# Graph neural network forward pass with edge-weighted dense matrix aggregation

A Trainium2 kernel in raw Bass, and a series of changes to it. Each change is traced through the code, then its result is given.

The kernel first turns the edge list into dense matrices in DRAM. For each chunk of eight edge tiles, PE and DVE find and sum repeated edges, and Pool adds the results into `in_mat` and `out_mat` by indirect DMA. After the last chunk it adds the summed attributes, ten tiles at a time, into the five `sum_tab` tables in the same way. Later passes stream pieces of these matrices, or of the float16 `count_mat`, through SBUF slots in `ring`: SP issues the loads, PE multiplies them with node features into PSUM, and ACT and DVE split operands into high and low parts and evacuate results. Each engine runs its own instruction stream. All ordering between streams, and between a DMA and its readers, comes from explicit semaphore waits on cumulative counts.

## The inputs

The reference program's inputs, by name, type and shape:

~~~text
x: float32 [3125, 256]
src: int32 [50000]
dst: int32 [50000]
edge_attr_64: float32 [50000, 64]
edge_weight: float32 [50000]
edge_weight_n2: float32 [50000]
L0_gnn_gamma: float32 [256]
L0_gnn_beta: float32 [256]
L0_gnn_W_in: float32 [256, 256]
L0_gnn_b_in: float32 [256]
L0_gnn_W_out: float32 [256, 256]
L0_gnn_b_out: float32 [256]
L0_gnn_W_x2i: float32 [512, 512]
L0_gnn_b_x2i: float32 [512]
L0_gnn_W_h2h: float32 [256, 512]
L1_gnn_Wl: float32 [3, 256, 256]
L1_gnn_bl: float32 [3, 256]
L1_gnn_Wr: float32 [3, 256, 256]
L1_gnn_We: float32 [3, 256, 64]
L1_gnn_be: float32 [3, 256]
L2_gnn_W_pre: float32 [256, 256]
L2_gnn_b_pre: float32 [256]
L2_gnn_W1: float32 [256, 256]
L2_gnn_b1: float32 [256]
L2_gnn_W2: float32 [256, 256]
L2_gnn_b2: float32 [256]
L2_gnn_W_post: float32 [256, 256]
L2_gnn_b_post: float32 [256]
L3_gnn_W: float32 [256, 256]
L3_gnn_b: float32 [256]
L3_gnn_gamma: float32 [256]
L3_gnn_beta: float32 [256]
~~~

## The kernel

This version passes the check below. Parts that the changes do not touch are left out, as marked.

~~~python
import math
from contextlib import ExitStack
import concourse.bass as bass
from concourse import mybir
F32 = mybir.dt.float32
F16 = mybir.dt.float16
BF16 = mybir.dt.bfloat16
I32 = mybir.dt.int32
U32 = mybir.dt.uint32
ALU = mybir.AluOpType
ACT = mybir.ActivationFunctionType
AX = mybir.AxisListType
P = 125
EPS = 1e-5
WIDE = 4
EC = 8
QUAD = 4
PIECES = 5
SUMS = 5
SC = 10
EXACT = 2048
def places(events):
    return {e: n + 1 for n, e in enumerate(events)}
def build_gnn(nc, x, src, dst, edge_attr, edge_w, edge_w2, gamma0, beta0, W_in, b_in, W_out, b_out, W_x2i, b_x2i,
              W_h2h, Wl, bl, Wr, We, be, W_pre, b_pre, W1, b1, W2, b2, W_post, b_post, W3, b3, gamma3, beta3, out):
    N, D = x.shape
    NT = N // P
    E, EA = edge_attr.shape
    ET = E // P
    CH = ET // EC
    AW = EA + 1
    COLS = WIDE * P
    LAYERS = Wl.shape[0]
    HALVES = D // 128
    RANGES = [(r * WIDE, min(WIDE, NT - r * WIDE)) for r in range(-(-NT // WIDE))]
    NR = len(RANGES)
    ROWS = NT // PIECES
    ZERO, REPEAT = 1000, 6
    SLAB = 128 * ZERO * REPEAT
    CELLS = -(-(N * N + QUAD * P) // SLAB) * SLAB
    in_mat = nc.dram_tensor("in_mat", [CELLS, 2], F32, kind="Internal").ap()
    out_mat = nc.dram_tensor("out_mat", [CELLS, 1], F32, kind="Internal").ap()
    count_mat = nc.dram_tensor("count_mat", [N, N], F16, kind="Internal").ap()
    sum_tab = [nc.dram_tensor(f"sum_tab{q}", [N + P, AW], F32, kind="Internal").ap() for q in range(SUMS)]
    attr_val = nc.dram_tensor("attr_val", [P, ET * AW], F32, kind="Internal").ap()
    sums_T = nc.dram_tensor("sums_T", [AW, N], F32, kind="Internal").ap()
    deg_rows = nc.dram_tensor("deg_rows", [2, N], F32, kind="Internal").ap()
    STEPS = [(0, r, m) for r in range(NR) for m in ("in", "out")] + [(p, r, "count") for p in range(1, 7) for r in range(NR)]
    LAST_OF = {}
    for m, (p, r, _) in enumerate(STEPS):
        LAST_OF[p, r] = m
    EPI = [(p, r) for p in range(7) for r in range(NR)]
    OUTS = {0: ["O"], 1: ["O"], 2: ["O"], 3: ["O", "O2"], 4: ["O"], 5: ["O", "O2"], 6: []}
    TRS = {0: ["T"], 1: ["T"], 2: ["T"], 3: ["T", "T2"], 4: [], 5: ["T2"], 6: []}
    TR_AT = places(["w%d" % i for i in range(2 * LAYERS + LAYERS)] + [("feat", t) for t in range(NT)]
                   + ["peak", "peak2"] + [(0, r, "T") for r in range(NR)] + [("sums", r) for r in range(NR)] + ["deg", "most"]
                   + [e for q in range(1, 7) for e in (["W_pre", "fold"] if q == 2 else []) + ([("M", q, 0), ("M", q, 1)] if q > 1 else [])
                      + [(p, r, s) for p, r in EPI if p == q for s in TRS[p]]] + [("F", t) for t in range(NT)])
    OUT_AT = places(["mean", "var"] + [("feat", t) for t in range(NT)]
                    + [(p, r, s, k) for p, r in EPI for s in OUTS[p] for k in range(RANGES[r][1])])
    NORM = [(p, r) for p, r in EPI if p in (0, 3, 5)]
    GATE_AT = places([(p, r, k) for p, r in NORM for k in range(RANGES[r][1])])
    NORM_AT = places(NORM + [("F", t) for t in range(NT)])
    NAT_AT = places([("feat", t) for t in range(NT)]
                    + [(p, r, k) for p, r in EPI if 1 <= p <= 5 for k in range(RANGES[r][1])])
    AGR_AT = places([(p, r) for p, r in EPI if p >= 4])
    LOAD = {}
    for wide in (False, True):
        landed = [0] * PIECES
        for m, (p, _, _) in enumerate(STEPS):
            for j in range(PIECES):
                n = m * PIECES + j
                s = n % 2 if p == 0 or wide else j
                if p:
                    landed[s] += 16
                LOAD[wide, m, j] = (s, landed[s])
    ROW_AT = {}
    rows_landed = [0, 0]
    for m, (p, _, _) in enumerate(STEPS):
        if p:
            rows_landed[m % 2] += 32 if p <= LAYERS else 16
            ROW_AT[m] = rows_landed[m % 2]
    with ExitStack() as ctx:
        def sb(name, shape, dt=F32):
            return ctx.enter_context(nc.sbuf_tensor(name, shape, dt))
        def sem(name):
            return ctx.enter_context(nc.semaphore(name))
        psum = ctx.enter_context(nc.psum_tensor("psum", [128, 8, 512], F32))
        X = sb("X", [128, NT * D])
        B = [sb(f"B{i}", [128, NT * D]) for i in range(3)]
# ... lines 91 to 95 left out
        wl1 = sb("wl1", [128, LAYERS * 4 * D])
        wE = sb("wE", [AW, LAYERS * D])
        brow = sb("brow", [96, 2 * D])
        ident = sb("ident", [128, 128])
# ... lines 100 to 105 left out
        CHUNK_STEPS = 7
# ... lines 107 to 124 left out
        def tiny(n, parts=P):
            so[0] += n
            return small[0:parts, so[0] - n:so[0]]
# ... lines 128 to 143 left out
        ROOM = 2.0 ** -max(0, math.ceil(math.log2(2 * E / 65504)))
# ... lines 145 to 153 left out
        def carve(n):
            ro[0] += n
            return ring[0:P, ro[0] - n:ro[0]]
# ... lines 157 to 198 left out
        def row_slots(m, j):
            r = STEPS[m][1]
            one = 2 * COLS if r < NR - 1 else 2 * RANGES[r][1] * P
            base = LOAD[False, m, j][0] * 2 * ROWS * COLS
            return ring[0:P, base:base + ROWS * one].rearrange("p (t x) -> p t x", t=ROWS)
        def slot(m, j, wide=False):
            p, r, what = STEPS[m]
            s, w = LOAD[wide, m, j][0], RANGES[r][1] * P
            if p and wide:
                a = ring[0:P, s * 2 * ROWS * COLS:s * 2 * ROWS * COLS + 2 * ROWS * w]
                return a.rearrange("p (t n c) -> p t n c", t=ROWS, c=2)
            if p == 0:
                a = row_slots(m, j)
                return a.rearrange("p t (n c) -> p t n c", c=2)[:, :, 0:w] if what == "in" else a[:, :, 0:w]
            base = s * ROWS * COLS
            return ring[0:P, base:base + ROWS * COLS].bitcast(F16)[:, 0:ROWS * w].rearrange("p (t n) -> p t n", t=ROWS)
        def split_slot(m, j):
            p, r, what = STEPS[m]
            w, a = RANGES[r][1] * P, row_slots(m, j)
            if what == "in":
                return a.bitcast(F16).rearrange("p t (n c) -> p t n c", c=4)[:, :, 0:w, 0:2]
            half = a.shape[2] // 2
            return a[:, :, half:half + w].bitcast(F16).rearrange("p t (c n) -> p t n c", c=2)
# ... lines 222 to 226 left out
        S = {n: sem(n) for n in names}
# ... lines 228 to 277 left out
        def ahead(work, m, j):
            n = m * PIECES + j
            for k in ([0, 1] if n == 0 else [n + 1]):
                if n < 2 * NR * PIECES and k < 2 * NR * PIECES:
                    work(*divmod(k, PIECES))
        SRC = {1: Xn, 2: Bn[0], 3: Bn[1], 4: Bn[0], 5: Bn[1], 6: Bn[0]}
        block = ctx.enter_context(nc.Block())
        Z_IN, Z_OUT = 2 * CELLS // SLAB, CELLS // SLAB
        @block.sync
        def _(sp):
# ... lines 288 to 300 left out
            for q in (0, 32, 64):
                row = lambda b: brow[q + b:q + b + 1, 0:D]
                for a, v in ((row(0), b_in), (brow[q:q + 1, D:2 * D], b_out), (brow[q + 1:q + 2, :], b_x2i),
                             (row(2), bl[0]), (row(3), bl[1]), (row(4), bl[2]), (row(5), b_post)):
                    sp.dma_start(a, r1(v)).then_inc(S["w_in"], 16)
            sp.dma_start(wE[EA:AW, :], be.rearrange("(a l) d -> a (l d)", a=1)).then_inc(S["w_in"], 16)
            def chunk(c, h, first):
                if not first:
                    sp.wait_ge(S["sums_done"], c - 1)
                sp.dma_start(attr[h][:, :, 0:EA], edge_attr_v[:, bass.ds(EC * c, EC), :]).then_inc(attr_in[h], 16)
            sp.wait_ge(S["prep"], 3)
            for h in range(2):
# ... lines 313 to 316 left out
            def load_tables():
                for q in range(SUMS):
                    sp.wait_ge(sc_done[q], 16 * ET // SUMS)
                for q in range(SUMS):
                    sp.dma_start(tab[q], sum_tab[q][0:N, :].rearrange("(t p) a -> p t a", p=P)).then_inc(S["tab_in"], 16)
            def piece(m, j, wide):
                p, r, what = STEPS[m]
                t0, nt = RANGES[r]
                c0, w = t0 * P, nt * P
                if (m, j) == (0, 0):
                    sp.wait_ge(S["in_done"], 16 * ET)
                    sp.wait_ge(S["out_sc_done"], 16 * ET)
                    for h in range(2):
                        sp.wait_ge(attr_stored[h], 8 * CH)
                if p and j == 0:
                    if m >= 2 and STEPS[m - 2][0] >= 1:
                        sp.wait_ge(S["agg_ready"], m - 1)
                        sp.wait_ge(S["piece_used"], (m - 1) * PIECES)
                    row = 0 if p <= LAYERS else 1
                    sp.dma_start(scale_row(m, w), deg_rows[row:row + 1, c0:c0 + w].to_broadcast([128, w])).then_inc(rows_in[m % 2], 16)
                    if p <= LAYERS:
                        sp.dma_start(sums_row(m, w), sums_T[:, c0:c0 + w]).then_inc(rows_in[m % 2], 16)
                n = m * PIECES + j
                to = slot(m, j, wide)
                if p == 0:
                    view = in_v if what == "in" else out_v
                    for i_ in range(ROWS):
                        if n >= 2:
                            if i_ < ROWS - 1:
                                sp.wait_ge(S["row_used"], (n - 2) * (ROWS - 1) + i_ + 1)
                            else:
                                sp.wait_ge(S["piece_used"], n - 1)
                        if what == "in":
                            a, cc, ww = to[:, i_].rearrange("p n c -> p (n c)"), 2 * c0, 2 * w
                        else:
                            a, cc, ww = to[:, i_], c0, w
                        sp.dma_start(a, view[:, j * ROWS + i_, cc:cc + ww]).then_inc(row_in[(n % 2) * ROWS + i_], 16)
                    return
                back = 2 if wide else PIECES
                if not ((p, r) == (1, 0) and j < back):
                    sp.wait_ge(S["piece_used"], n - back + 1)
                view = in_v if wide else count_v
                if wide:
                    to, c0, w = to.rearrange("p t n c -> p t (n c)"), 2 * c0, 2 * w
                sp.dma_start(to, view[:, j * ROWS:(j + 1) * ROWS, c0:c0 + w]).then_inc(load_in[LOAD[wide, m, j][0]], 16)
            def degrees():
                load_tables()
                for c in range(2):
                    sp.wait_ge(count_stored[c], 16 * ((NR * PIECES + 1 - c) // 2))
                sp.wait_ge(S["piece_used"], 2 * NR * PIECES)
                sp.wait_ge(S["tr_read"], TR_AT["deg"])
                sp.dma_start(sums_T, sumsT_s).then_inc(S["deg_rows_out"], 16)
                for c in range(2):
                    sp.dma_start(deg_rows[c].rearrange("(t p) -> t p", p=P), degT_s[:, c, 0:P]).then_inc(S["deg_rows_out"], 16)
                sp.wait_ge(S["deg_rows_out"], 48)
                sp.wait_ge(S["out_done"], OUT_AT[0, NR - 1, "O", RANGES[-1][1] - 1])
                for a, wt in ((w_pre, W_pre), (w_1, W1), (w_2, W2), (w_post, W_post), (w_3, W3)):
                    sp.dma_start(a, wv(wt)).then_inc(S["w2_in"], 16)
            def end(wide):
                for t in range(NT):
                    sp.wait_ge(S["norm_ready"], NORM_AT["F", t])
                    sp.dma_start(out[t * P:(t + 1) * P, :], Xn[:, t]).then_inc(S["y_stored"], 16)
                sp.wait_ge(S["y_stored"], 16 * NT)
            run_schedule(sp, piece, lambda *_: None, degrees=degrees, end=end)
        @block.gpsimd
        def _(pool):
            pool.memset(ident[:, :], 0.0).then_inc(S["mask_step"], 1)
            pool.memset(upper_f, 1.0).then_inc(S["mask_step"], 1)
            pool.iota(own, pattern=[[0, 1]], base=0, channel_multiplier=1, allow_small_or_imprecise_dtypes=True).then_inc(S["masks"], 1)
            pool.wait_ge(S["mask_step"], 2)
            pool.affine_select(out=ident[:, :], in_=ident[:, :], compare_op=ALU.not_equal, fill=1.0,
                               base=0, pattern=[[-1, 128]], channel_multiplier=1).then_inc(S["masks"], 1)
            pool.affine_select(out=upper_f, in_=upper_f, compare_op=ALU.is_gt, fill=0.0,
                               base=0, pattern=[[1, P]], channel_multiplier=-1).then_inc(S["masks"], 1)
            pool.wait_ge(S["masks"], 3)
            pool.tensor_copy(upper, upper_f).then_inc(S["ident16_ready"], 1)
            pool.tensor_copy(ident16[:, :], ident[:, :]).then_inc(S["ident16_ready"], 1)
            pool.wait_ge(S["zero_in"], 16 * Z_IN)
            pool.wait_ge(S["zero_out"], 16 * Z_OUT)
            def chunk(c, h, first):
                turn = pool.to_reg(c * 5 + 5)
                done = [pool.to_reg(c * (16 * EC) + 16 * k) for k in range(0, EC, QUAD)]
                pool.wait_ge(S["masks"], 3)
                pool.wait_ge(S["at_ready"], turn)
                for quad in range(EC // QUAD):
                    for s, mat, at, v in (("in_done", in_mat, at_in, val_in[h]),
                                          ("out_sc_done", out_mat, at_out, val_out[h].unsqueeze(2))):
                        if quad or h or not first:
                            pool.wait_ge(S["masks"], 3)
                            pool.wait_ge(S[s], done[quad])
                        for k in range(QUAD * quad, QUAD * quad + QUAD):
                            pool.indirect_dma_start(out=mat, out_offset=bass.IndirectOffsetOnAxis(ap=at[h][:, k:k + 1], axis=0),
                                                    in_=v[:, k], in_offset=None, compute_op=ALU.add).then_inc(S[s], 16)
            for h in range(2):
                chunk(h, h, True)
            with pool.Fori(1, CH // 2) as i:
                for h in range(2):
                    chunk(i * 2 + h, h, False)
            for h in range(2):
                pool.wait_ge(attr_stored[h], 8 * CH)
            pool.wait_ge(S["zero_sum"], 16 * SUMS)
            pool.dma_start(sc_val[0], attr_val[:, 0:SC * AW]).then_inc(sc_in[0], 16)
            def sums(c, h, first, last):
                done = [pool.to_reg(c * (16 * SC // SUMS) + 16 * g) for g in range(SC // SUMS)]
                here, turn = pool.to_reg((c + (2 - h)) * 8), pool.to_reg(c + 1)
                pool.wait_ge(S["masks"], 3)
                pool.wait_ge(sc_in[h], here)
                pool.wait_ge(S["sc_at"], turn)
                for k in range(SC):
                    if k >= SUMS or h or not first:
                        pool.wait_ge(S["masks"], 3)
                        pool.wait_ge(sc_done[k % SUMS], done[k // SUMS])
                    pool.indirect_dma_start(out=sum_tab[k % SUMS],
                                            out_offset=bass.IndirectOffsetOnAxis(ap=at_sum_now[h][:, k:k + 1], axis=0),
                                            in_=sc_val[h][:, k * AW:(k + 1) * AW], in_offset=None,
                                            compute_op=ALU.add).then_inc(sc_done[k % SUMS], 16)
                    if k == SUMS - 1 and not last:
                        pool.dma_start(sc_val[1 - h], attr_val[:, bass.ds((c + 1) * (SC * AW), SC * AW)]).then_inc(sc_in[1 - h], 16)
                        pool.tensor_copy(at_sum_now[1 - h], at_sum[:, bass.ds((c + 1) * SC, SC)]).then_inc(S["sc_at"], 1)
            pool.tensor_copy(at_sum_now[0], at_sum[:, 0:SC]).then_inc(S["sc_at"], 1)
            for h in range(2):
                sums(h, h, True, False)
            with pool.Fori(1, ET // SC // 2 - 1) as i:
                for h in range(2):
                    sums(i * 2 + h, h, False, False)
            for h in range(2):
                sums(ET // SC - 2 + h, h, False, h == 1)
        @block.scalar
        def _(act):
            act.wait_ge(S["raw_in"], 16 * 3 * LAYERS)
            act.wait_ge(S["zeros"], 1)
            for mat, n, s in ((in_mat, Z_IN, "zero_in"), (out_mat, Z_OUT, "zero_out")):
                flat = mat.rearrange("a b -> (a b)")
                for j in range(n):
                    act.dma_start(flat[j * SLAB:(j + 1) * SLAB].rearrange("(p k a) -> p k a", p=128, k=REPEAT),
                                  zero_block.unsqueeze(1).to_broadcast([128, REPEAT, ZERO])).then_inc(S[s], 16)
            for i_, v in enumerate((b_pre, b1, b2, b3, gamma3, beta3)):
                act.dma_start(cols[:, i_, :], v.rearrange("(h p) -> p h", p=128), allow_slow_non_contiguous=True).then_inc(S["ocol"], 16)
            for i_ in range(2 * LAYERS):
                act.wait_ge(S["tr_done"], TR_AT["w%d" % i_])
                wt = (w_lT if i_ < LAYERS else w_rT)[i_ % LAYERS]
                act.activation(wt, trp[:, i_ % 2, :].rearrange("p (k n) -> p k n", k=2), ACT.Copy).then_inc(S["tr_read"], 1)
# ... lines 459 to 470 left out
            def spread(c):
                now = bass.ds(EC * c, EC)
                act.activation(cell_b, cell_in[:, now].unsqueeze(2).to_broadcast([P, EC, P]), ACT.Copy).then_inc(S["bcast"], 1)
                act.activation(dst_b, dst_f[:, now].unsqueeze(2).to_broadcast([P, EC, P]), ACT.Copy).then_inc(S["bcast"], 1)
            def chunk(c, h, first, last=False):
                if not last:
                    act.wait_ge(S["cell_T"], c + 1)
                    spread(c + 1)
                act.wait_ge(S["sums_done"], c + 1)
                if not first:
                    act.wait_ge(attr_stored[h], (c - h) * 8)
                act.activation(val_attr[h].rearrange("p (b k n) -> p b k n", b=2, k=4), sum_attr, ACT.Copy).then_inc(S["vals_ready"], 1)
                act.wait_ge(S["vals_ready"], c + 1)
                act.dma_start(attr_val[:, bass.ds(c * (EC * AW), EC * AW)], val_attr[h]).then_inc(attr_stored[h], 16)
            spread(0)
            for h in range(2):
                chunk(h, h, True)
            with act.Fori(1, CH // 2 - 1) as i:
                for h in range(2):
                    chunk(i * 2 + h, h, False)
            for h in range(2):
                chunk(CH - 2 + h, h, False, h == 1)
            def high_parts(m, j):
                p, r, what = STEPS[m]
                w, c0 = RANGES[r][1] * P, RANGES[r][0] * P
                n = m * PIECES + j
                values = slot(m, j)[:, :, :, 1] if what == "in" else slot(m, j)
                q = (m // 2) * PIECES + j
                if what == "in" and q >= 2:
                    act.wait_ge(count_stored[q % 2], 16 * (q // 2))
                    act.wait_ge(S["count_max"], q - 1)
                def landed_(i_):
                    act.wait_ge(row_in[(n % 2) * ROWS + i_], 16 * (n // 2 + 1))
                def count(i_):
                    landed_(i_)
                    act.activation(count_s[:, q % 2, i_, 0:w], slot(m, j)[:, i_, :, 0], ACT.Copy).then_inc(S["count_copied"], 1)
                for i_ in range(ROWS):
                    if what == "in":
                        for k in ((0, 1) if i_ == 0 else (i_ + 1,)):
                            if k < ROWS:
                                count(k)
                        act.wait_ge(S["count_copied"], q * ROWS + i_ + 1)
                    else:
                        landed_(i_)
                    act.activation(split_slot(m, j)[:, i_, :, 0], values[:, i_], ACT.Copy, scale=scale0[0:P, 1:2]).then_inc(S["hi_ready"], 1)
                if what == "in":
                    act.wait_ge(S["count_copied"], (q + 1) * ROWS)
                    act.dma_start(count_v[:, j * ROWS:(j + 1) * ROWS, c0:c0 + w], count_s[:, q % 2, :, 0:w]).then_inc(count_stored[q % 2], 16)
            def piece(m, j, wide):
                ahead(high_parts, m, j)
            def evac_T(p, r, s, to, col=None):
                w = RANGES[r][1] * P
                act.wait_ge(S["tr_done"], TR_AT[p, r, s])
                if col is None:
                    act.activation(to[:, :, 0:w], trp[:, :, 0:w], ACT.Copy).then_inc(S["tr_read"], 1)
                else:
                    act.activation(to[:, 0, 0:w], trp[:, 0, 0:w], ACT.Identity, bias=col[:, 0:1])
                    act.activation(to[:, 1, 0:w], trp[:, 1, 0:w], ACT.Identity, bias=col[:, 1:2]).then_inc(S["tr_read"], 1)
            def stage(p, r, s, wide):
                t0, nt = RANGES[r]
                m = LAST_OF[p, r]
                w = nt * P
                if s == "A" and p in (4, 5):
# ... lines 534 to 574 left out
            def degrees():
                for r, (t0, nt) in enumerate(RANGES):
                    act.wait_ge(S["tr_done"], TR_AT["sums", r])
                    act.activation(sumsT_s[:, t0 * P:(t0 + nt) * P], trp[0:AW, r % 2, 0:nt * P], ACT.Copy).then_inc(S["tr_read"], 1)
                act.wait_ge(S["deg_step"], SUMS)
                act.activation(root, deg, ACT.Sqrt, bias=1.0).then_inc(S["stat"], 1)
            def begin(p, wide):
# ... lines 582 to 588 left out
                if p == 1:
                    act.wait_ge(S["norm_ready"], NORM_AT[0, NR - 1])
                else:
                    act.wait_ge(S["nat_ready"], NAT_AT[p - 1, NR - 1, RANGES[-1][1] - 1])
                act.wait_ge(S["scale_ready"], p)
                act.wait_ge(S["piece_used"], (7 * (p - 1) + 14) * PIECES)
# ... lines 595 to 597 left out
            def end(wide):
# ... lines 599 to 606 left out
                def normalise(r):
                    t0, nt = RANGES[r]
                    act.wait_ge(S["last_scales"], r + 1)
                    for k in range(nt):
                        act.activation(Xn[:, t0 + k], Xn[:, t0 + k], ACT.Identity, bias=last_shift[r % 2][:, k:k + 1],
                                       scale=last_rstd[r % 2][:, k:k + 1]).then_inc(S["norm_ready"], 1)
                for r, (t0, nt) in enumerate(RANGES):
                    act.wait_ge(S["mv_ready"], len(NORM) + r + 1)
                    act.activation(last_std[r % 2][:, 0:nt], last_mv[r % 2][:, 0:nt, 1], ACT.Sqrt, bias=eps[0:P, :]).then_inc(S["std_ready"], 1)
                    if r:
# ... lines 617 to 630 left out
        def _(pe):
            pe.wait_ge(S["masks"], 3)
            pe.wait_ge(S["ident16_ready"], 2)
            pe.wait_ge(S["raw_in"], 16 * 3 * LAYERS)
# ... lines 635 to 659 left out
            for t in range(NT + 1):
# ... lines 661 to 668 left out
                if t:
# ... lines 670 to 673 left out
                    for hh in range(2):
                        pe.matmul(outp(u), hT(u)[:, hh], w_io[:, hh], start=hh == 0, stop=False)
                    pe.matmul(outp(u), pick[:, 0:1].to_broadcast([96, P]), bias16[:, :], start=False, stop=True).then_inc(S["out_done"], 1)
            pe.wait_ge(S["out_read"], NT)
            def chunk(c, h, first):
                pe.wait_ge(S["bcast"], c * 2 + 2)
                if h or not first:
                    pe.wait_ge(S["eq_ready"], c)
                    pe.wait_ge(S["eq_step"], c * CHUNK_STEPS)
                for k in range(EC):
                    pe.transpose(cellT[:, k // 4, k % 4], cell_b[:, k], ident[0:P, 0:P])
                for k in range(EC):
                    last = pe.transpose(dstT[:, k // 4, k % 4], dst_b[:, k], ident[0:P, 0:P])
                last.then_inc(S["cell_T"], 1)
                if not first:
                    pe.wait_ge(S["at_ready"], (c - 1) * 5)
                for a in range(EC):
                    q = a // QUAD * QUAD
                    if a == q:
                        pe.wait_ge(S["eq_step"], c * CHUNK_STEPS + 1 + a // QUAD)
                    for b in range(q, q + QUAD):
                        n = 10 if b < a else 9
                        pe.matmul(sum_w[h][:, a, 0:n], same_cell[:, b, a - q], weights[:, bass.ds(EC * c + b, 1), 0:n],
                                  start=(a == 0 and b == 0), stop=False, skip_group_check=True)
                pe.wait_ge(S["eq_ready"], c + 1)
                pe.wait_ge(attr_in[h], (c + (2 - h)) * 8)
                if h or not first:
                    pe.wait_ge(S["vals_ready"], c)
                for k in range(EC):
                    pe.matmul(sum_attr[:, k // 4, k % 4], same_dst[:, k], attr[h][:, k], start=(k % 4 == 0), stop=True, skip_group_check=True)
                pe.wait_ge(S["eq_step"], c * CHUNK_STEPS + 4)
                for k in range(EC):
                    pe.matmul(sum_w[h][:, k, 9:10], before_cell[:, k], weights[:, 0, 0:1], start=False, stop=True, skip_group_check=True)
                    last = pe.matmul(n_dst[h][:, k:k + 1], before_dst[:, k], weights[:, 0, 0:1], start=False, stop=True, skip_group_check=True)
                last.then_inc(S["sums_done"], 1)
            for h in range(2):
                chunk(h, h, True)
            with pe.Fori(1, CH // 2) as i:
                for h in range(2):
                    chunk(i * 2 + h, h, False)
            pe.wait_ge(S["vals_ready"], CH)
            pe.wait_ge(S["at_ready"], 5 * CH)
            pe.wait_ge(S["tr_read"], TR_AT["feat", NT - 1])
            pe.wait_ge(S["peak_ready"], 1)
# ... lines 718 to 720 left out
            pe.wait_ge(S["tr_read"], TR_AT["peak"])
            pe.matmul(trp[:, 0, 0:2], ident[0:1, 0:1].to_broadcast([1, 128]), power2[0:1, :], start=True, stop=True).then_inc(S["tr_done"], 1)
            def piece(m, j, wide):
                p, r, what = STEPS[m]
                t0, nt = RANGES[r]
                w = nt * P
                source = None if p == 0 else SRC[p]
                if j == 0:
                    if m >= 2:
                        pe.wait_ge(S["agg_ready"], m - 1)
                    if r == 0 and p == 1 and wide:
                        pe.wait_ge(S["norm_ready"], NORM_AT[0, NR - 1])
                    elif r == 0 and p > 1 and wide:
                        pe.wait_ge(S["nat_ready"], NAT_AT[p - 1, NR - 1, RANGES[-1][1] - 1])
                if p:
                    s, v = LOAD[wide, m, j]
                    pe.wait_ge(load_in[s], v)
                elif r == 0:
                    pe.wait_ge(S["feat_split"], j + 1 + (PIECES if what == "out" else 0))
                a = acc(m)
                rhs = slot(m, j, wide)
                if p and r == 0 and not wide:
                    pe.wait_ge(S["split_lo"], (p - 1) * PIECES + j + 1)
                for i_ in range(ROWS):
                    t = j * ROWS + i_
                    if p == 0:
                        pe.wait_ge(S["lo_ready"], m * NT + t + 1)
                    for hh in range(2):
                        f = slice(hh * 128, (hh + 1) * 128)
                        if p == 0:
                            for k, (c, d) in enumerate(((0, 0), (0, 1), (1, 0))):
                                last = pe.matmul(a[:, hh, 0:w], halves[what == "out"][:, t, f, c], split_slot(m, j)[:, i_, :, d],
                                                 start=t == 0 and k == 0, stop=t == NT - 1 and k == 2, skip_group_check=True)
                        elif not wide:
                            for c in range(2):
                                last = pe.matmul(a[:, hh, 0:w], parts[:, c, t, f], rhs[:, i_, :],
                                                 start=t == 0 and c == 0, stop=t == NT - 1 and c == 1, skip_group_check=True)
                        else:
                            last = pe.matmul(a[:, hh, 0:w], source[:, t, f], rhs[:, i_, :, 0],
                                             start=t == 0, stop=t == NT - 1, skip_group_check=True)
                    if p == 0 and i_ < ROWS - 1:
                        last.then_inc(S["row_used"], 1)
                    if t == NT - 2 and p >= 4:
                        for hh in range(2):
                            for k in range(nt):
                                f = slice(hh * 128, (hh + 1) * 128)
                                for own_rows, one in ([(source[:, t0 + k, f], ident)] if wide else
                                                      [(parts[:, c, t0 + k, f], ident16) for c in range(2)]):
                                    pe.matmul(a[:, hh, k * P:(k + 1) * P], own_rows, one[0:P, 0:P],
                                              start=False, stop=False, skip_group_check=True)
                    if t == NT - 2 and 1 <= p <= LAYERS:
                        pe.wait_ge(rows_in[m % 2], ROW_AT[m])
                        pe.wait_ge(S["wE_ready"], p)
                        for hh in range(2):
                            pe.matmul(a[:, hh, 0:w], wE_s[:, hh * 128:(hh + 1) * 128], sums_row(m, w),
                                      start=False, stop=False, skip_group_check=True)
                last.then_inc(S["piece_used"], 1)
# ... lines 778 to 836 left out
            def wait_out(n):
                if n - 2 in readers:
                    s_, v_ = readers[n - 2]
                    pe.wait_ge(S[s_], v_)
            def degrees():
                for r, (t0, nt) in enumerate(RANGES):
                    pe.wait_ge(S["tr_read"], TR_AT["sums", r] - 2)
                    if r == 0:
                        pe.wait_ge(S["deg_step"], SUMS - 1)
                    for k in range(nt):
                        last = pe.transpose(trp[0:AW, r % 2, k * P:(k + 1) * P], tab[0][:, t0 + k], ident[0:P, 0:P])
                    last.then_inc(S["tr_done"], 1)
                pe.wait_ge(S["deg_step"], SUMS + 3)
                pe.wait_ge(S["tr_read"], TR_AT["sums", NR - 1])
                pe.transpose(trp[0:NT, 0, 0:P], inv_deg, ident[0:P, 0:P])
                pe.transpose(trp[0:NT, 1, 0:P], dinv, ident[0:P, 0:P]).then_inc(S["tr_done"], 1)
                pe.wait_ge(S["tr_read"], TR_AT["deg"])
                pe.wait_ge(S["deg_step"], SUMS + 4)
                pe.transpose(trp[0:1, 0, 0:P], top1, ident[0:P, 0:P]).then_inc(S["tr_done"], 1)
            def begin(p, wide):
# ... lines 857 to 877 left out
                pe.wait_ge(S["tr_read"], TR_AT["M", p, 0])
                pe.matmul(trp[:, 1, 0:1], ident[0:1, 0:1].to_broadcast([1, 128]), most[0:1, :], start=True, stop=True).then_inc(S["tr_done"], 1)
            def end(wide):
                for t in range(NT):
# ... lines 882 to 885 left out
                    else:
                        pe.wait_ge(S["gate_used"], len(GATE_AT) + t - 1)
                    for hh in range(2):
                        last = pe.transpose(trp[0:P, t % 2, hh * 128:(hh + 1) * 128], outT[:, hh, t * P:(t + 1) * P], ident[:, :])
# ... lines 890 to 892 left out
        def _(dve):
            links, links_at_branch = [0], []
            def link(ins):
                links[0] += 1
                ins.then_inc(S["link_s"], 1)
                dve.wait_ge(S["link_s"], links[0])
# ... lines 899 to 928 left out
            dve.wait_ge(S["prep"], 7)
            dve.wait_ge(S["masks"], 3)
            for d, k, base in ((dump_in, cell_in, N * N), (dump_out, cell_out, N * N), (dump_dst, dst_f, N)):
                dve.tensor_scalar(d, k, -1.0, float(base), ALU.mult, ALU.add).then_inc(S["prep"], 1)
# ... lines 933 to 937 left out
            dve.tensor_scalar(dump_dst, dump_dst, own, None, ALU.add).then_inc(S["prep"], 1)
            dve.wait_ge(S["prep"], 11 + 2 * QUAD)
            dve.wait_ge(S["w_in"], 16 * 26)
            part16 = [B[0][0:96, k * D:(k + 1) * D].bitcast(BF16) for k in range(3)]
# ... lines 942 to 975 left out
            dve.memset(go_in, 0.0).then_inc(S["edges_ready"], 1)
            def chunk(c, h, first):
                now = bass.ds(EC * c, EC)
                dve.wait_ge(S["cell_T"], c + 1)
                if h or not first:
                    dve.wait_ge(S["sums_done"], c)
                for q in range(EC // QUAD):
                    own_cell = cell_in[:, bass.ds(EC * c + QUAD * q, QUAD)].unsqueeze(2).unsqueeze(3).to_broadcast([P, QUAD, QUAD, P])
                    dve.tensor_tensor(same_cell[:, QUAD * q:QUAD * q + QUAD], cellT[:, q].unsqueeze(1).to_broadcast([P, QUAD, QUAD, P]),
                                      own_cell, ALU.is_equal).then_inc(S["eq_step"], 1)
                dve.tensor_tensor(same_dst.rearrange("p (b k) n -> p b k n", b=2), dstT,
                                  dst_f[:, now].rearrange("p (b k) -> p b k", b=2).unsqueeze(3).to_broadcast([P, 2, 4, P]),
                                  ALU.is_equal).then_inc(S["eq_ready"], 1)
                dve.wait_ge(S["eq_step"], c * CHUNK_STEPS + 2)
                own_tile = same_cell.rearrange("p (q k) j n -> p q (k j) n", q=2)[:, :, 0:QUAD * QUAD:QUAD + 1]
                dve.tensor_tensor(before_cell.rearrange("p (q k) n -> p q k n", q=2), own_tile,
                                  upper.unsqueeze(1).unsqueeze(1).to_broadcast([P, 2, QUAD, P]), ALU.mult).then_inc(S["eq_step"], 1)
                dve.wait_ge(S["eq_ready"], c + 1)
                dve.tensor_tensor(before_dst, same_dst, upper.unsqueeze(1).to_broadcast([P, EC, P]), ALU.mult).then_inc(S["eq_step"], 1)
                dve.wait_ge(S["sums_done"], c + 1)
                n_cell = sum_w[h][:, :, 9]
                dve.scalar_tensor_tensor(out=go_in, in0=n_cell, scalar=1.0, in1=dump_in[:, now], op0=ALU.min, op1=ALU.mult).then_inc(S["eq_step"], 1)
                dve.scalar_tensor_tensor(out=go_out, in0=n_cell, scalar=1.0, in1=dump_out[:, now], op0=ALU.min, op1=ALU.mult).then_inc(S["eq_step"], 1)
                dve.scalar_tensor_tensor(out=go_dst, in0=n_dst[h], scalar=1.0, in1=dump_dst[:, now], op0=ALU.min, op1=ALU.mult).then_inc(S["eq_step"], 1)
                if not first:
                    dve.wait_ge(S["in_done"], (c - 1) * (16 * EC))
                    dve.wait_ge(S["out_sc_done"], (c - 1) * (16 * EC))
                dve.tensor_reduce(val_in[h], sum_w[h][:, :, 0:6].rearrange("p k (c i) -> p k c i", i=3), AX.X, ALU.add).then_inc(S["at_ready"], 1)
                dve.tensor_reduce(val_out[h], sum_w[h][:, :, 6:9], AX.X, ALU.add).then_inc(S["at_ready"], 1)
                dve.wait_ge(S["eq_step"], c * CHUNK_STEPS + 7)
                dve.tensor_tensor(at_in[h], go_in, cell_in[:, now], ALU.add).then_inc(S["at_ready"], 1)
                dve.tensor_tensor(at_out[h], go_out, cell_out[:, now], ALU.add).then_inc(S["at_ready"], 1)
                dve.tensor_tensor(at_sum[:, now], go_dst, dst_f[:, now], ALU.add).then_inc(S["at_ready"], 1)
                dve.wait_ge(S["at_ready"], c * 5 + 5)
            for h in range(2):
                chunk(h, h, True)
# ... lines 1012 to 1102 left out
            def degrees():
                dve.wait_ge(S["tab_in"], 16 * SUMS)
                for q in range(1, SUMS):
                    dve.tensor_tensor(tab[0], tab[0], tab[q], ALU.add).then_inc(S["deg_step"], 1)
                    dve.wait_ge(S["deg_step"], q)
                dve.tensor_copy(deg, tab[0][:, :, EA]).then_inc(S["deg_step"], 1)
                dve.wait_ge(S["deg_step"], SUMS)
                dve.tensor_scalar(inv_deg, deg, 1.0, None, ALU.max).then_inc(S["deg_step"], 1)
                dve.wait_ge(S["deg_step"], SUMS + 1)
                dve.reciprocal(inv_deg, inv_deg).then_inc(S["deg_step"], 1)
                dve.wait_ge(S["stat"], 4)
                dve.reciprocal(dinv, root).then_inc(S["deg_step"], 1)
                dve.wait_ge(S["tr_done"], TR_AT["deg"])
                dve.tensor_copy(degT_s[:, :, 0:P], trp[0:NT, 0:2, 0:P]).then_inc(S["tr_read"], 1)
                dve.tensor_reduce(top1, top_count, AX.X, ALU.max).then_inc(S["deg_step"], 1)
                dve.wait_ge(S["tr_done"], TR_AT["most"])
                link(dve.tensor_reduce(most[0:1, :], trp[0:1, 0, 0:P], AX.X, ALU.max))
                dve.tensor_copy(flag[0:1, :], most[0:1, :]).then_inc(S["flag_ready"], 1)
                dve.sem_inc(S["tr_read"], 1)
            def piece(m, j, wide):
                p, r, what = STEPS[m]
                ahead(low_parts, m, j)
                if what == "in":
                    q = (m // 2) * PIECES + j
                    dve.wait_ge(S["count_copied"], (q + 1) * ROWS)
                    dve.tensor_reduce(top_count[:, q:q + 1], count_s[:, q % 2, :, 0:RANGES[r][1] * P], AX.XY, ALU.max).then_inc(S["count_max"], 1)
            def degrees_and_count():
                degrees()
                links_at_branch.append(links[0])
            def begin(p, wide):
# ... lines 1133 to 1166 left out
                if p <= LAYERS:
                    dve.tensor_scalar(wE_s, wE[:, (p - 1) * D:p * D], scale[0:AW, :], None, ALU.mult).then_inc(S["wE_ready"], 1)
                if wide:
                    return
# ... lines 1171 to 1176 left out
            def end(wide):
# ... lines 1178 to 1185 left out
                def scales(r):
                    nt, h = RANGES[r][1], r % 2
                    dve.wait_ge(S["std_ready"], len(NORM) + r + 1)
                    if r >= 2:
                        dve.wait_ge(S["norm_ready"], NORM_AT["F", sum(RANGES[r - 2]) - 1])
# ... lines 1191 to 1193 left out
                for r, (t0, nt) in enumerate(RANGES):
                    for k in range(nt):
                        t = t0 + k
                        dve.wait_ge(S["tr_done"], TR_AT["F", t])
                        dve.tensor_tensor(Xn[:, t], Xn[:, t], trp[0:P, t % 2, 0:D], ALU.add).then_inc(S["gate_used"], 1)
                        dve.wait_ge(S["gate_used"], len(GATE_AT) + t + 1)
                        link(dve.bn_stats(bn6[:, k], Xn[:, t]))
                        last = dve.bn_aggr(last_mv[r % 2][:, k], bn6[:, k])
# ... lines 1202 to 1206 left out
_INS = ['x', 'src', 'dst', 'edge_attr_64', 'edge_weight', 'edge_weight_n2', 'L0_gnn_gamma', 'L0_gnn_beta', 'L0_gnn_W_in',
# ... lines 1208 to 1210 left out
def kernel(**inputs):
# ... lines 1212 to 1217 left out
    for name in _INS:
        a = _np.ascontiguousarray(inputs[name])
        arrays[f"in_{name}"] = a
        args.append(nc.dram_tensor(f"in_{name}", a.shape, _mybir.dt.from_np(a.dtype), kind="ExternalInput").ap())
    out = nc.dram_tensor("out_0", arrays["in_x"].shape, F32, kind="ExternalOutput").ap()
# ... lines 1223 to 1226 left out
~~~

## The check

Each version is built for the chip and then run in the instruction-level simulator with its race detector on. The run must end, and the outputs must be finite and agree with the reference within bounds. A version can fail by a data race (a PSUM bank conflict among them), a semaphore race, a deadlock, NaN or inf, wrong values, a read of memory that it has not written, or a refusal by the build. The simulator fills memory that was never written with NaN and refuses most reads of bytes that still belong to an earlier tile.

## Change 1, to the kernel above

~~~diff
--- before.py
+++ after.py
@@ -416,31 +416,22 @@
                 pool.wait_ge(attr_stored[h], 8 * CH)
             pool.wait_ge(S["zero_sum"], 16 * SUMS)
             pool.dma_start(sc_val[0], attr_val[:, 0:SC * AW]).then_inc(sc_in[0], 16)
-            def sums(c, h, first, last):
-                done = [pool.to_reg(c * (16 * SC // SUMS) + 16 * g) for g in range(SC // SUMS)]
-                here, turn = pool.to_reg((c + (2 - h)) * 8), pool.to_reg(c + 1)
-                pool.wait_ge(S["masks"], 3)
-                pool.wait_ge(sc_in[h], here)
-                pool.wait_ge(S["sc_at"], turn)
+            pool.tensor_copy(at_sum_now[0], at_sum[:, 0:SC]).then_inc(S["sc_at"], 1)
+            for c in range(ET // SC):
+                h = c % 2
+                pool.wait_ge(sc_in[h], 16 * (c // 2 + 1))
+                pool.wait_ge(S["sc_at"], c + 1)
                 for k in range(SC):
-                    if k >= SUMS or h or not first:
-                        pool.wait_ge(S["masks"], 3)
-                        pool.wait_ge(sc_done[k % SUMS], done[k // SUMS])
+                    before = 16 * (c * (SC // SUMS) + k // SUMS)
+                    if before:
+                        pool.wait_ge(sc_done[k % SUMS], before)
                     pool.indirect_dma_start(out=sum_tab[k % SUMS],
                                             out_offset=bass.IndirectOffsetOnAxis(ap=at_sum_now[h][:, k:k + 1], axis=0),
                                             in_=sc_val[h][:, k * AW:(k + 1) * AW], in_offset=None,
                                             compute_op=ALU.add).then_inc(sc_done[k % SUMS], 16)
-                    if k == SUMS - 1 and not last:
-                        pool.dma_start(sc_val[1 - h], attr_val[:, bass.ds((c + 1) * (SC * AW), SC * AW)]).then_inc(sc_in[1 - h], 16)
-                        pool.tensor_copy(at_sum_now[1 - h], at_sum[:, bass.ds((c + 1) * SC, SC)]).then_inc(S["sc_at"], 1)
-            pool.tensor_copy(at_sum_now[0], at_sum[:, 0:SC]).then_inc(S["sc_at"], 1)
-            for h in range(2):
-                sums(h, h, True, False)
-            with pool.Fori(1, ET // SC // 2 - 1) as i:
-                for h in range(2):
-                    sums(i * 2 + h, h, False, False)
-            for h in range(2):
-                sums(ET // SC - 2 + h, h, False, h == 1)
+                    if k == SUMS - 1 and c < ET // SC - 1:
+                        pool.dma_start(sc_val[1 - h], attr_val[:, (c + 1) * SC * AW:(c + 2) * SC * AW]).then_inc(sc_in[1 - h], 16)
+                        pool.tensor_copy(at_sum_now[1 - h], at_sum[:, (c + 1) * SC:(c + 2) * SC]).then_inc(S["sc_at"], 1)
         @block.scalar
         def _(act):
             act.wait_ge(S["raw_in"], 16 * 3 * LAYERS)
~~~

The change replaces Pool's `sums` function and its `pool.Fori` loop with a Python loop over all `ET // SC` chunks, whose waits use constants instead of registers. Two things are to be checked: whether each wait on `sc_done[k % SUMS]` still covers every earlier scatter into the same `sum_tab`, and whether `sc_val[1 - h]` and `at_sum_now[1 - h]` are refilled only after the scatters reading them have finished.

Chunk `c` issues ten scatters, and `k % SUMS` sends two of them to each of the five tables, each adding 16 to that table's semaphore. Before scatter `k`, its table has been sent `2 * c + k // SUMS` scatters, and `before = 16 * (c * (SC // SUMS) + k // SUMS)` is 16 times that number. It is zero only for `c` = 0 and `k` below 5, where no scatter into that table precedes and `zero_sum` has been awaited. Each wait covers every earlier scatter into its table.

The refill stands after scatter `k` = 4. By then Pool has waited for all five semaphores at `32 * c`, which includes every scatter of chunk `c - 1`, the last readers of `sc_val[1 - h]` and `at_sum_now[1 - h]`. In chunk 0 no scatter has read that half.

The readers are ordered too. Half `h` has been sent `c // 2 + 1` loads, matching `16 * (c // 2 + 1)`, and `sc_at` must reach `c + 1`. The second is the kind of wait the Trainium skill's page GPSIMD Engine Reference requires where a Pool instruction reads partitions that another Q7 core wrote in the preceding one.

Verdict: it passes the check.

Result: the version passed the check.

## Change 2, to the kernel above

~~~diff
--- before.py
+++ after.py
@@ -19,6 +19,7 @@
 SUMS = 5
 SC = 10
 EXACT = 2048
+SPLIT = (slice(0, 120), slice(120, P))
 def places(events):
     return {e: n + 1 for n, e in enumerate(events)}
 def build_gnn(nc, x, src, dst, edge_attr, edge_w, edge_w2, gamma0, beta0, W_in, b_in, W_out, b_out, W_x2i, b_x2i,
@@ -72,7 +73,7 @@
                 n = m * PIECES + j
                 s = n % 2 if p == 0 or wide else j
                 if p:
-                    landed[s] += 16
+                    landed[s] += 32
                 LOAD[wide, m, j] = (s, landed[s])
     ROW_AT = {}
     rows_landed = [0, 0]
@@ -350,7 +351,8 @@
                             a, cc, ww = to[:, i_].rearrange("p n c -> p (n c)"), 2 * c0, 2 * w
                         else:
                             a, cc, ww = to[:, i_], c0, w
-                        sp.dma_start(a, view[:, j * ROWS + i_, cc:cc + ww]).then_inc(row_in[(n % 2) * ROWS + i_], 16)
+                        for q in SPLIT:
+                            sp.dma_start(a[q], view[q, j * ROWS + i_, cc:cc + ww]).then_inc(row_in[(n % 2) * ROWS + i_], 16)
                     return
                 back = 2 if wide else PIECES
                 if not ((p, r) == (1, 0) and j < back):
@@ -358,11 +360,12 @@
                 view = in_v if wide else count_v
                 if wide:
                     to, c0, w = to.rearrange("p t n c -> p t (n c)"), 2 * c0, 2 * w
-                sp.dma_start(to, view[:, j * ROWS:(j + 1) * ROWS, c0:c0 + w]).then_inc(load_in[LOAD[wide, m, j][0]], 16)
+                for q in SPLIT:
+                    sp.dma_start(to[q], view[q, j * ROWS:(j + 1) * ROWS, c0:c0 + w]).then_inc(load_in[LOAD[wide, m, j][0]], 16)
             def degrees():
                 load_tables()
                 for c in range(2):
-                    sp.wait_ge(count_stored[c], 16 * ((NR * PIECES + 1 - c) // 2))
+                    sp.wait_ge(count_stored[c], 16 * len(SPLIT) * ((NR * PIECES + 1 - c) // 2))
                 sp.wait_ge(S["piece_used"], 2 * NR * PIECES)
                 sp.wait_ge(S["tr_read"], TR_AT["deg"])
                 sp.dma_start(sums_T, sumsT_s).then_inc(S["deg_rows_out"], 16)
@@ -497,10 +500,10 @@
                 values = slot(m, j)[:, :, :, 1] if what == "in" else slot(m, j)
                 q = (m // 2) * PIECES + j
                 if what == "in" and q >= 2:
-                    act.wait_ge(count_stored[q % 2], 16 * (q // 2))
+                    act.wait_ge(count_stored[q % 2], 16 * len(SPLIT) * (q // 2))
                     act.wait_ge(S["count_max"], q - 1)
                 def landed_(i_):
-                    act.wait_ge(row_in[(n % 2) * ROWS + i_], 16 * (n // 2 + 1))
+                    act.wait_ge(row_in[(n % 2) * ROWS + i_], 16 * len(SPLIT) * (n // 2 + 1))
                 def count(i_):
                     landed_(i_)
                     act.activation(count_s[:, q % 2, i_, 0:w], slot(m, j)[:, i_, :, 0], ACT.Copy).then_inc(S["count_copied"], 1)
@@ -515,7 +518,8 @@
                     act.activation(split_slot(m, j)[:, i_, :, 0], values[:, i_], ACT.Copy, scale=scale0[0:P, 1:2]).then_inc(S["hi_ready"], 1)
                 if what == "in":
                     act.wait_ge(S["count_copied"], (q + 1) * ROWS)
-                    act.dma_start(count_v[:, j * ROWS:(j + 1) * ROWS, c0:c0 + w], count_s[:, q % 2, :, 0:w]).then_inc(count_stored[q % 2], 16)
+                    for part in SPLIT:
+                        act.dma_start(count_v[part, j * ROWS:(j + 1) * ROWS, c0:c0 + w], count_s[part, q % 2, :, 0:w]).then_inc(count_stored[q % 2], 16)
             def piece(m, j, wide):
                 ahead(high_parts, m, j)
             def evac_T(p, r, s, to, col=None):
~~~

The change splits each row load, piece load and count store into two DMAs, over partitions 0–119 and 120–124, and changes semaphore counts to match. Two things are to be checked: whether every wait on `row_in`, `load_in` and `count_stored` requires both DMAs of each transfer it covers, and whether the two `SPLIT` slices address matching partitions of source and destination and together cover all `P`.

A row load now adds 16 twice to `row_in[(n % 2) * ROWS + i_]`. Piece `n` is load number `n // 2 + 1` on that semaphore, and `landed_` waits for 32 times this. Likewise `landed[s]` grows by 32 while each piece puts 2 × 16 on its `load_in`. SP issues a slot's next pair only after `piece_used` counts the slot's previous piece, or, for a row load other than a piece's last, after `row_used` counts that row of it, so a later pair cannot fill an earlier count. For count stores, `q // 2` earlier ones share the semaphore and ACT waits for 32 times that; SP's wait in `degrees` takes 32 for every store of each parity. The Trainium skill's page DMA: Bandwidth & Descriptors says only a full increment shows that data has landed, and each of these waits asks for both.

The slices are 0 to 119 and 120 to 124, disjoint and together 125, which is `P`. Both index dim 0 on each side: `a[q]` with `view[q, ...]`, `to[q]` with `view[q, ...]`, `count_s[part, ...]` with `count_v[part, ...]`. The other indices are unchanged, so each pair moves exactly the former transfer.

Verdict: it passes the check.

Result: the version passed the check.

## Change 3, on top of change 2

~~~diff
--- before.py
+++ after.py
@@ -73,7 +73,7 @@
                 n = m * PIECES + j
                 s = n % 2 if p == 0 or wide else j
                 if p:
-                    landed[s] += 32
+                    landed[s] += 16
                 LOAD[wide, m, j] = (s, landed[s])
     ROW_AT = {}
     rows_landed = [0, 0]
~~~

The change sets the step by which `landed[s]` grows for each piece after pass 0 to 16 instead of 32. Two things are to be checked: whether the value in `LOAD` that `pe` awaits on `load_in[s]` equals the total increment of all DMAs `sp` has issued into that slot, and whether each slot's matmuls start only after all `P` partitions of the piece have landed.

In the version it starts from, `sp` issues two DMAs for every piece after pass 0, one per slice of `SPLIT`, and each adds 16 to `load_in[LOAD[wide, m, j][0]]`. A piece therefore adds 32. With `landed[s] += 16`, the first piece of pass 1, step `m = 2 * NR` with `j` = 0, gets slot 0 and the value 16, in the wide branch as well.

PE executes `pe.wait_ge(load_in[s], v)` with `v` = 16 while both DMAs may be in flight. The DMA over partitions 0 to 119 can raise the semaphore to 16, and so can the one over 120 to 124. No line orders their completions, so the wait does not say which has landed. The Trainium skill's page DMA: Bandwidth & Descriptors adds that two transfers sharing a semaphore can reach such a count with neither complete.

The matmuls read `rhs` over all 125 partitions, so they may start on bytes still missing. Slot 0's second piece then waits for 32, which the first pair alone already reaches. That fault comes later; the first wait is already ambiguous.

Verdict: it fails with a semaphore race.

Result: the version failed with a semaphore race.

~~~text
SemaphoreRace: PE (I-10156) waits for semaphore $189 load_in0 >= 16, which can be met by SP (I-1209) (incremented it to 16) and also by SP (I-1210) (incremented it to 32): on hardware the wait may pass after either.
~~~
